# A change to a kernel

A Trainium2 kernel in raw Bass. Each change is traced through the code before it is run; then its result is given, and at the end why.

## The inputs

From the reference program:

~~~python
kernel_name = 'mk_macaron_d1_jaxref_r8_e076c8'
~~~

The reference program's inputs, by name, type and shape:

~~~text
L0_attn_hidden_states: float32 [8, 256, 256]
L0_attn_Wq: float32 [256, 192]
L0_attn_Wk: float32 [256, 192]
L0_attn_Wv: float32 [256, 384]
L0_attn_Wa: float32 [256, 6]
L0_attn_Wb: float32 [256, 6]
L0_attn_Wg: float32 [256, 384]
L0_attn_Wo: float32 [384, 256]
L0_attn_conv_wq: float32 [192, 4]
L0_attn_conv_wk: float32 [192, 4]
L0_attn_conv_wv: float32 [384, 4]
L0_attn_A_log: float32 [6]
L0_attn_dt_bias: float32 [6]
L0_attn_norm_weight: float32 [64]
L0_ffn_gate_w: float32 [8, 256]
L0_ffn_w1: float32 [8, 256, 176]
L0_ffn_w2: float32 [8, 176, 256]
L0_ffn_w3: float32 [8, 256, 176]
L0_ffn_sw1: float32 [256, 176]
L0_ffn_sw2: float32 [176, 256]
L0_ffn_sw3: float32 [256, 176]
~~~

## The kernel

This version passes the check below. Parts that the changes do not touch are left out, as marked.

~~~python
from contextlib import ExitStack
import concourse.bass as bass
from concourse import mybir
ALU = mybir.AluOpType
ACT = mybir.ActivationFunctionType
AX_X = mybir.AxisListType.X
F32 = mybir.dt.float32
F32R = mybir.dt.float32r
BF16 = mybir.dt.bfloat16
I32 = mybir.dt.int32
P = 128
B, T, D = 8, 256, 256
CH = 32
# ... lines 14 to 16 left out
NT = NG * NC
KD = D // P
NP = NT // 2
TOK = NT * P
E, HID = 8, 176
NE = E + 1
UP = 2 * HID
HH = HID // 2
# ... lines 25 to 27 left out
H, DK, DV = 6, 32, 64
QK, VD = H * DK, H * DV
FEAT = 2 * QK + VD
FM = FEAT // P
GAB = VD + 2 * H
KO = VD // P
INST = NT * H
IH = INST // 32
SENT = (6, 3, 3)
assert sum(SENT) * 8 == INST
TAPS = 4
PAD = TAPS - 1
EARLY = 2
POOL_ROWS = 3
EPS = 1e-5
GTOK = NC * P
GX = 2 * GTOK // P + E - 1
NX = NG * GX
MAXT = GTOK // P
TOP = 2
XR, YR, GR = 4, 4, 8
XS = 3
ZW = GX * D // 4
FRONT = 12
JOBS = ([("sh", n) for n in range(FRONT)] + [("ex", x) for x in range(NX)]
        + [("sh", n) for n in range(FRONT, NT)])
NJ = len(JOBS)
EXJ = [q for q, (kind, _) in enumerate(JOBS) if kind == "ex"]
FIRST = [EXJ[g * GX] for g in range(NG)]
LAST = [EXJ[g * GX + GX - 1] for g in range(NG)]
POS1 = 4
PAIRS = E // 2
PP = 3
LOWS, LOWV = PP, PAIRS - PP + 1
def of_kind(kind, q):
    return sum(k == kind for k, _ in JOBS[:q + 1])
def used(total, ring, r):
    return (total - r + ring - 1) // ring
def shared_at(n):
    return [i for kind, i in JOBS if kind == "sh"].index(n) + 1
C_ID, C_TRI, C_STR, C_BLK = 0, P, 2 * P, 3 * P
C_INC = 4 * P
C_NST = C_INC + CH
C_TIE = C_NST + CH
C_TWO = C_TIE + E * E
C_ONE = C_TWO + E
C_LT = C_ONE + E
C_UPTO = C_LT + P
C_FULL = C_UPTO + E * E
C_SLOT = C_FULL + MAXT
C_ALL = C_SLOT + GX + 1
def constants(np):
    c = np.zeros((P, C_ALL), np.float32)
    p = np.arange(P)
    same = p[:, None] // CH == p[None, :] // CH
    c[:, C_ID:C_ID + P] = np.eye(P)
# ... lines 84 to 98 left out
def macaron(nc, x, wq, wk, wv, wg, wa, wb, wo, cwq, cwk, cwv, a_log, dt_bias, nw, gate_w,
# ... lines 100 to 103 left out
    def at(name, off, shape, dt=F32):
        n = 4
        for s in shape[1:]:
            n *= s
        assert off + n <= room, (name, off + n, room)
        return nc.alloc_sbuf_tensor_at(name, shape, dt, offset=base + off)
# ... lines 110 to 112 left out
    xres = at("xres", 0, [P, NT, D])
    xhi = at("xhi", 16 * KB, [P, KD, TOK], F32R)
    xlo = at("xlo", 32 * KB, [P, KD, TOK], F32R)
    xres = at("xres", 0, [P, NT, D])
# ... lines 117 to 119 left out
    ident = at("ident", o, [P, C_ALL])
    o += 4 * C_ALL
    stats = at("stats", o, [P, NT, 6])
    o += 4 * NT * 6
    moments = at("moments", o, [P, NT, 2])
    o += 4 * NT * 2
    vareps = at("vareps", o, [P, NT])
    o += 4 * NT
    stdev = at("stdev", o, [P, NT])
    o += 4 * NT
    rstd = at("rstd", o, [P, NT])
    o += 4 * NT
    offset = at("offset", o, [P, NT])
    o += 4 * NT
    cw = at("cw", o, [P, FM, TAPS])
    o += 4 * FM * TAPS
    alog, dtb = at("alog", o, [P, H]), at("dtb", o + 32, [P, H])
    o += 64
    nwt = at("nwt", o, [P, 1])
    o += 32
    gr = at("gr", o, [P, KD, E])
# ... lines 141 to 146 stand in the diff
    FA = XN + 4 * 4 * D
    triu = ident[:, C_TRI:C_TRI + P]
    strict = ident[:, C_STR:C_STR + P]
    blocks = ident[:, C_BLK:C_BLK + P]
    incl = ident[:, C_INC:C_INC + CH]
    nstrict = ident[:, C_NST:C_NST + CH]
    tie = ident[:, C_TIE:C_TIE + E * E]
    upto = ident[:, C_UPTO:C_UPTO + E * E].rearrange("p (a b) -> p a b", a=E)
    W13B = 4 * NE * KD * UP
    W2B = 4 * NE * 2 * D
    ffn = []
    for f in range(2):
        t = {}
        t["w13h"] = at(f"w13h_{f}", F, [P, NE, KD, UP], F32R)
        t["w13l"] = at(f"w13l_{f}", F + W13B, [P, NE, KD, UP], F32R)
        t["w2h"] = at(f"w2h_{f}", F + 2 * W13B, [HH, NE, 2, D], F32R)
        t["w2l"] = at(f"w2l_{f}", F + 2 * W13B + W2B, [HH, NE, 2, D], F32R)
        t["r13"] = at(f"r13_{f}", F + W13B if f == 0 else 16 * KB, [P, NE, KD, UP])
        t["r2"] = at(f"r2_{f}", F + 2 * W13B + W2B, [HH, NE, 2, D])
# ... lines 166 to 171 stand in the diff
                                ("less", [P, NG, NC, E], F32), ("m01", [P, NG, NC, TOP, E], F32),
                                ("mt", [P, NG, NC, TOP, E], F32), ("s01", [P, NG, NC, TOP], F32),
                                ("den", [P, NG, NC], F32), ("rden", [P, NG, NC], F32),
                                ("full", [P, NG, E, MAXT], F32), ("tiles", [P, NG, E], F32),
                                ("run", [P, NG, E, E], F32), ("ends", [P, NG, E], F32),
                                ("starts", [P, NG, E], F32), ("posb", [P, NG, NC, E], F32),
                                ("own", [P, NG, GX, E], F32), ("owned", [P, NG, GX], F32),
                                ("owner", [P, NG, 32], I32), ("posi", [P, NG, NC * TOP], I32),
                                ("c01", [P, NG, NC, TOP], F32), ("chosen", [P, NG, NC + 1, E], BF16),
                                ("before_b", [P, P], BF16), ("ones_b", [P, P], BF16)):
            if name == "owner":
                r = (r + 63) // 64 * 64
            t[name] = at(f"{name}_{f}", r, shape, dt)
            n = 2 if dt == BF16 else 4
            for d in shape[1:]:
                n *= d
            if name == "xin" and f == 0:
                zero = at("zero", r, [P, ZW])
                assert 4 * ZW <= 4 * XR * D + 4 * XS * KD * P
            if name == "yg":
                assert n >= 4 * NG * NC * E * E
# ... lines 193 to 199 left out
    wo_r = at("wo_r", o, [P, KO, D])
    AEND = o + 4 * KO * D
# ... lines 202 to 206 left out
    woh = at("woh", o, [P, KO, D], F32R)
    wol = at("wol", o + 4 * KO * D, [P, KO, D], F32R)
    o += 8 * KO * D
# ... lines 210 to 213 left out
    wgabh = at("wgabh", o, [P, KD, GAB], F32R)
    wgabl = at("wgabl", o + 4 * KD * GAB, [P, KD, GAB], F32R)
    o += 8 * KD * GAB
    cb = at("cb", o, [P, 2, B, PAD + T])
    o += 8 * B * (PAD + T)
    YS = o
    ysum0 = at("ysum0", YS, [P, B, T])
    y = at("y", o + 4 * B * T, [P, NG, NC, NQ, CH])
    o += 8 * B * T
    assert o <= FEND, (o, FEND)
    SL = 4 * INST * CH
    assert 12 * KD * FEAT >= SL and 2 * SL <= 8 * KD * (FEAT + GAB) + 4 * B * (PAD + T)
    dec = at("dec", BR, [P, INST, CH])
    kT = at("kT", BR + SL, [P, NT, QK])
    qgT = at("qgT", BR + 2 * SL, [P, NT, QK])
    kb = at("kb", YS, [P, NT // 2, QK])
    tt = at("tt", BR + 3 * SL, [P, INST, CH])
    assert o >= BR + 4 * SL
    ab = at("ab", o, [P, NT, 2 * H])
    o += 4 * NT * 2 * H
# ... lines 234 to 242 stand in the diff
    SB = 4 * NG * VD
    dlt, tmpS, tmpR = (at(n, TL + i * SB, [P, NG, VD]) for i, n in enumerate(["dlt", "tmpS", "tmpR"]))
    osq = tmpR
    assert 4 * IH * 256 <= SB
    tmpU = at("tmpU", TL, [P, IH, 256])
    tmpP = at("tmpP", TL + SB, [P, IH, POOL_ROWS * CH])
    oh = at("oh", TL + 3 * SB, [P, NG, KO, P], F32R)
    ol = at("ol", TL + 4 * SB, [P, NG, KO, P], F32R)
    R = at("R", XN, [P, NG, VD])
    rhsd = at("rhsd", TL, [P, INST, CH])
    ltn = at("ltn", TL, [P, INST, CH])
    sqs = [at("sq0", XN, [P, NT // 2, P]), at("sq1", TL + 4 * TOK, [P, NT // 2, P])]
    ysums = [ysum0, at("ysum1", TL, [P, B, T])] * (FM // 2)
    ysums[FM - 1] = at("ysum5", 40 * KB, [P, B, T])
    o = TL + 5 * SB
    assert o >= TL + SL
    kq = at("kq", 16 * KB, [P, 2, NT, QK])
    X = at("X", 16 * KB, [P, IH, CH, CH])
    U = at("U", 16 * KB + SL, [P, IH, CH, CH])
    S = at("S", 42 * KB, [P, 2, NG, VD])
    ps = ctx.enter_context(nc.psum_tensor("ps", [P, 8, 512], F32))
    sorted_x = [nc.dram_tensor(f"sorted_x{g}", [GX * P, D], F32, kind="Internal").ap() for g in range(NG)]
    sorted_y = [nc.dram_tensor(f"sorted_y{g}", [GX * P, D], F32, kind="Internal").ap() for g in range(NG)]
    tri_out = nc.dram_tensor("tri_out", [NQ, INST, CH, CH], F32, kind="Internal").ap()
    inv_in = nc.dram_tensor("inv_in", [NQ, INST, CH, CH], F32, kind="Internal").ap()
    names = (
        "x_in0 x_in1 const_in rw_sh rw_sd rw_p0 rw_p1 rw_p2 rw_p3 rw_2 rgate rattn small_in x_out0 x_out1 tri_w tri_r inv_w inv_a inv_r "
# ... lines 270 to 276 stand in the diff
        "u_init row_ok inv_ok "
        "r_ok R_ok d_ok dlt_ok o_ok o_ev su_ok S_ok "
        "ost_ok osd_ok on_ok ot_ok oh_ok ol_ok wo_ok wo_ev").split()
    s = {n: sem(n) for n in names + [f"xin{r}" for r in range(XR)] + [f"yst{r}" for r in range(YR)]
         + [f"yg{r}" for r in range(GR)]}
    def gview(r):
        return r.rearrange("p (c b t) -> p c b t", c=TPC, b=NQ)
    def acc3(pe, dst, lh, ll, rh, rl, start, stop, **kw):
        pe.matmul(dst, ll, rh, start=start, stop=False, **kw)
        pe.matmul(dst, lh, rl, start=False, stop=False, **kw)
        return pe.matmul(dst, lh, rh, start=False, stop=stop, **kw)
    block = ctx.enter_context(nc.Block())
    def evicted(f, q):
        if JOBS[q][0] == "ex":
            return s["y_ok"], NX * f + of_kind("ex", q)
        return s["sh_ok"], NT * f + of_kind("sh", q)
    @block.sync
    def _(sp):
        def load_up(f, e0, e1, sm):
            t = ffn[f]
            for k in range(KD):
                r = slice(k * P, (k + 1) * P)
                for w, sw, c in ((w1, sw1, slice(0, HID)), (w3, sw3, slice(HID, UP))):
# ... lines 300 to 304 left out
        def load_shared_down(f, sm):
            for k in range(2):
                sp.dma_start(ffn[f]["r2"][:, E, k, :], sw2[k * HH:(k + 1) * HH, :]).then_inc(s[sm], 16)
        def load_down(f):
            for k in range(2):
                sp.dma_start(ffn[f]["r2"][:, 0:E, k, :],
                             w2[:, k * HH:(k + 1) * HH, :].rearrange("e p d -> p e d")).then_inc(s["rw_2"], 16)
# ... lines 312 to 315 left out
        def clear_sorted(g):
            sp.wait_ge(s["zero_ok"], 1)
            rows = sorted_x[g].rearrange("(p r) d -> p (r d)", p=P)
            for i in range(GX * D // ZW):
                sp.dma_start(rows[:, i * ZW:(i + 1) * ZW], zero[:, :]).then_inc(s[f"zeroed{g}"], 16)
        def sorted_tiles(f):
            def load(i):
# ... lines 323 to 327 left out
                if i >= XR:
                    sp.wait_ge(s["t1_ok"], NX * f + i - XR + 1)
                sp.dma_start(ffn[f]["xin"][:, i % XR, :],
                             sorted_x[g][j * P:(j + 1) * P, :]).then_inc(s[f"xin{i % XR}"], 16)
            def store(i):
                g, j = divmod(i, GX)
                sp.wait_ge(s["y_ok"], NX * f + i + 1)
# ... lines 335 to 341 left out
        sp.dma_start(ident[:, :], consts[:, :]).then_inc(s["const_in"], 16)
# ... lines 343 to 408 left out
        for n in range(0, NT, 2):
            g, c = divmod(n, NC)
            sp.wait_ge(s["cmb_ok"], NT + n + 2)
# ... lines 412 to 417 left out
    def _(pe):
        def layernorm(ph, g):
            if ph == 0 and g == 0:
                pe.wait_ge(s["const_in"], 16)
            for n in range(g * NC, (g + 1) * NC):
# ... lines 423 to 427 left out
                for k in range(KD):
                    mm = pe.transpose(ps[:, m % 4, k * 2 * P + (n % 2) * P:k * 2 * P + (n % 2) * P + P],
                                      xn[:, src, k * P:(k + 1) * P], ident[:, C_ID:C_ID + P])
                mm.then_inc(s["tr_ok"], 1)
        def scores(f, g):
            if g == 0:
                pe.wait_ge(s["wgt_lo"], 1)
            for c in range(NC):
# ... lines 436 to 439 left out
                for k in range(KD):
                    mm = acc3(pe, ps[:, 4 + g, 256 + c * E:256 + (c + 1) * E], xhi[:, k, tok], xlo[:, k, tok],
                              gh[:, k, :], gl[:, k, :], k == 0, k == KD - 1, skip_group_check=True)
            mm.then_inc(s["sc_ok"], 1)
        def positions(f, g):
# ... lines 445 to 451 left out
            for n in range(NC):
                later = NC - n
                mm = pe.matmul(ps[:, 4 + g, 320 + (n + 1) * E:320 + (NC + 1) * E].rearrange("p (n e) -> p n e", e=E),
                               t["ones_b"][:, :], chosen[:, g, n:n + 1, :].broadcast_to((P, later, E)),
                               start=False, stop=(n == NC - 1), skip_group_check=True)
            mm.then_inc(s["pos_ok"], 1)
        def feed_forward(f):
            t = ffn[f]
            expert = {}
            def turn_in(q):
                x_ = JOBS[q][1]
                pe.wait_ge(s[f"xin{x_ % XR}"], 16 * (used(NX, XR, x_ % XR) * f + x_ // XR + 1))
                if x_ >= 2:
                    pe.wait_ge(s["xl_ok"], NX * f + x_ - 1)
                for k in range(KD):
                    mm = pe.transpose(ps[:, 2 + x_ % 2, k * P:(k + 1) * P], t["xin"][:, x_ % XR, k * P:(k + 1) * P],
                                      ident[:, C_ID:C_ID + P])
                mm.then_inc(s["t1_ok"], 1)
            def up(q):
                kind, i = JOBS[q]
                if q == 0:
                    pe.wait_ge(s["wlo_sh"], 2 * f + 1)
                if q in FIRST[:1]:
                    pe.wait_ge(s["wlo_p"], LOWS * f + PP)
                    pe.wait_ge(s["wlo_v"], LOWV * f + PAIRS - PP)
                if q >= 2:
                    pe.wait_ge(s["a_ok"], NJ * f + q - 1)
                dst = ps[:, q % 2, 0:UP]
                if kind == "sh":
                    pe.wait_ge(s["xlo_ok"], NP * 2 * f + i // 2 + 1)
                    tok = slice(i * P, (i + 1) * P)
                    for k in range(KD):
                        mm = acc3(pe, dst, xhi[:, k, tok], xlo[:, k, tok], t["w13h"][:, E, k, :], t["w13l"][:, E, k, :],
                                  k == 0, k == KD - 1)
                else:
                    pe.wait_ge(s["xl_ok"], NX * f + i + 1)
                    e = bass.ds(expert[i], 1)
                    for k in range(KD):
                        mm = acc3(pe, dst, t["xh"][:, i % XS, k, :], t["xl"][:, i % XS, k, :],
                                  t["w13h"][:, e, k, :].rearrange("p o c -> p (o c)"),
# ... lines 492 to 503 stand in the diff
                if q == 0:
                    pe.wait_ge(s["wlo_sh"], 2 * f + 2)
# ... lines 506 to 511 stand in the diff
                dst = ps[:, 6 + q % 2, 0:D]
                for k in range(2):
                    if kind == "sh":
                        wh, wl = t["w2h"][:, E, k, :], t["w2l"][:, E, k, :]
                    else:
                        e = bass.ds(expert[i], 1)
                        wh = t["w2h"][:, e, k, :].rearrange("p o c -> p (o c)")
# ... lines 519 to 525 stand in the diff
                    if q == FIRST[g] - 1:
                        pe.wait_ge(s["owner_ok"], NG * f + g + 1)
                        _, regs = nc.values_load_multi_w_load_instructions(
                            t["owner"][0:1, g, 0:GX], engines=[pe.engine], min_val=0, max_val=E - 1,
                            skip_runtime_bounds_check_because="a count of experts, cut off at the last one on VectorE")
                        expert.update({g * GX + j: v for j, v in enumerate(regs)})
                if q < NJ:
# ... lines 533 to 542 stand in the diff
            job = [0]
            def bank():
                n = job[0]
                job[0] += 1
                if n >= 4:
                    pe.wait_ge(s["pj_ev"], n - 3)
                return n % 4
            def features(m):
                for ch in range(NCHUNK):
                    n = bank()
                    c = slice(ch * CHUNK, (ch + 1) * CHUNK)
                    f = slice(m * P, (m + 1) * P)
                    for k in range(KD):
                        mm = acc3(pe, ps[:, n, :], wqkvh[:, k, f], wqkvl[:, k, f], xhi[:, k, c], xlo[:, k, c],
                                  k == 0, k == KD - 1)
                    mm.then_inc(s["pj_ok"], 1)
            def gate_tiles(r):
                for i in range(4 * r, 4 * r + 4):
                    n = bank()
                    c = slice(i * P, (i + 1) * P)
                    for k in range(KD):
                        mm = acc3(pe, ps[:, n, 0:GAB], xhi[:, k, c], xlo[:, k, c], wgabh[:, k, :], wgabl[:, k, :],
                                  k == 0, k == KD - 1)
                    mm.then_inc(s["pj_ok"], 1)
            def turn(m):
                pe.wait_ge(s["conv_ok"], m + 1)
                for r in range(4):
                    if m > 0:
                        pe.wait_ge(s["tq_ev"], 4 * (m - 1) + r + 1)
                    for i in range(4):
                        g, c = divmod(4 * r + i, NC)
                        mm = pe.transpose(ps[:, 4 + r, i * P:(i + 1) * P],
                                          y[:, g, c, :, :].rearrange("p b t -> p (b t)"),
                                          ident[:, C_ID:C_ID + P])
                    mm.then_inc(s["tq_ok"], 1)
# ... lines 578 to 588 left out
        def decays():
            pe.wait_ge(s["pj_ev"], FM * NCHUNK + NT)
            pe.wait_ge(s["g_ok"], 1)
            gall = small["g"][:, :, :].rearrange("p n h -> p (n h)")
            for r, m in enumerate((triu, strict, blocks)):
                mm = pe.matmul(ps[:, 0, r * INST:(r + 1) * INST], m, gall, start=True, stop=True)
            mm.then_inc(s["cum_ok"], 1)
# ... lines 596 to 604 left out
        def grams(turn):
            pe.wait_ge(s["dec_ok"], INST * CH // 512)
            pe.wait_ge(s["ge_ok"], 1)
            for i in range(INST):
# ... lines 609 to 617 left out
                for q in range(NQ):
                    r = slice(CH * q, CH * q + CH)
                    mm = pe.matmul(ps[r, bank, (i % 8) * 2 * CH:(i % 8 + 1) * 2 * CH], kT[r, n, f], kq[r, :, n, f],
                                   start=True, stop=True)
                if i % 8 == 7:
                    mm.then_inc(s["gm_ok"], 1)
            turn(FM - 1)
        def chunk_steps():
# ... lines 626 to 636 left out
            def predict(c):
                pe.wait_ge(s["S_ok"], c)
                for g, h, r, v in each():
                    mm = pe.matmul(ps[r, g, v], kT[r, g * NC + c, h * DK:(h + 1) * DK], S[r, c % 2, g, v],
                                   start=True, stop=True)
                mm.then_inc(s["r_ok"], 1)
            def within(c):
                for g, h, r, v in each():
                    mm = pe.matmul(ps[r, 4 + g, v], dec[r, (g * NC + c) * H + h, :], dlt[r, g, v],
                                   start=(c == 0 and h == 0), stop=True, skip_group_check=True)
                mm.then_inc(s["o_ok"], 1)
            def turn(c):
                pe.wait_ge(s["on_ok"], c + 1)
                for g in range(NG):
                    if c > 0:
                        pe.wait_ge(s["wo_ev"], NG * (c - 1) + g + 1)
                    for k in range(KO):
                        mm = pe.transpose(ps[:, 6 + g, k * P:(k + 1) * P],
                                          qkv[:, g * NC + c, 2 * QK + k * P:2 * QK + (k + 1) * P],
                                          ident[:, C_ID:C_ID + P])
                    mm.then_inc(s["ot_ok"], 1)
            def deltas(c):
# ... lines 659 to 661 left out
                for g, h, r, v in each():
                    mm = pe.matmul(ps[r, 2 + g, v], tt[r, (g * NC + c) * H + h, :], R[r, g, v],
                                   start=True, stop=True)
                mm.then_inc(s["d_ok"], 1)
# ... lines 666 to 670 left out
            def update(c):
                for g, h, r, v in each():
                    mm = pe.matmul(ps[r, g, v], qkv[r, g * NC + c, QK + h * DK:QK + (h + 1) * DK],
                                   dlt[r, g, v], start=True, stop=True)
                mm.then_inc(s["su_ok"], 1)
            def project_out(c):
                for g in range(NG):
                    pe.wait_ge(s["ol_ok"], NG * c + g + 1)
                    for k in range(KO):
                        mm = acc3(pe, ps[:, 6 + g, 0:D], oh[:, g, k, :], ol[:, g, k, :],
                                  woh[:, k, :], wol[:, k, :], k == 0, k == KO - 1)
                    mm.then_inc(s["wo_ok"], 1)
# ... lines 683 to 715 left out
    def _(act):
        def layernorm(ph, g):
            if g == 0 and ph == 1:
                act.wait_ge(s["moe_ok"], 1)
# ... lines 720 to 737 left out
            for m in range(base // 2, base // 2 + NP // 2):
                act.wait_ge(s["tr_ok"], NT * ph + 2 * m + 2)
                act.copy(xhi[:, :, m * 2 * P:(m + 1) * 2 * P],
# ... lines 741 to 747 left out
        def high_shared_up(f):
            act.wait_ge(s["rw_sh"], 16 * 4 * (f + 1))
            act.copy(ffn[f]["w13h"][:, E, :, :], ffn[f]["r13"][:, E, :, :]).then_inc(s["whi_sh"], 1)
        def high_shared_down(f):
            act.wait_ge(s["rw_sd"], 16 * 2 * (f + 1))
            act.copy(ffn[f]["w2h"][:, E, :, :], ffn[f]["r2"][:, E, :, :]).then_inc(s["whi_sh"], 1)
        def high_pair(f, p):
            act.wait_ge(s[f"rw_p{p}"], 16 * 4 * (f + 1))
            es = slice(2 * p, 2 * p + 2)
            act.copy(ffn[f]["w13h"][:, es, :, :], ffn[f]["r13"][:, es, :, :]).then_inc(s["whi_p"], 1)
        def high_down(f):
            act.wait_ge(s["rw_2"], 32 * (f + 1))
            act.copy(ffn[f]["w2h"][:, 0:E, :, :], ffn[f]["r2"][:, 0:E, :, :]).then_inc(s["whi_2"], 1)
        def feed_forward(f):
            t = ffn[f]
            def silu(q):
                act.wait_ge(s["up_ok"], NJ * f + q + 1)
                if q >= 2:
                    act.wait_ge(s["a_ok"], NJ * f + q - 1)
                act.activation(t["sil"][:, q % 2, :], ps[:, q % 2, 0:HID], ACT.Silu).then_inc(s["silu_ok"], 1)
            def high_in(q):
                i = JOBS[q][1]
                act.wait_ge(s["t1_ok"], NX * f + i + 1)
                if i >= XS:
                    act.wait_ge(s["up_ok"], NJ * f + EXJ[i - XS] + 1)
# ... lines 773 to 778 stand in the diff
                act.copy(t["ah"][:, q % 2, :, :],
                         ps[0:HH, 4 + q % 2, 0:D].rearrange("p (k t) -> p k t", k=2)).then_inc(s["ah_ok"], 1)
            def result(q):
                i = JOBS[q][1]
                act.wait_ge(s["dn_ok"], NJ * f + q + 1)
                uses = used(NX, YR, i % YR) * f + i // YR
# ... lines 785 to 799 stand in the diff
                act.wait_ge(s["cmb_ok"], NT + n + 2)
                for q in range(1, NQ, 2):
                    act.dma_start(out[g * NQ + q, c * CH:(c + 2) * CH].rearrange("(c t) d -> t c d", t=CH),
                                  xres[CH * q:CH * q + CH, n:n + 2, :]).then_inc(s["x_out1"], 16)
        def project():
            act.wait_ge(s["rattn"], 16 * 13)
            act.wait_ge(s["moe_ok"], 1)
            act.copy(wqkvh[:, :, :], wqkv_r[:, :, :]).then_inc(s["attn_hi"], 1)
            act.copy(wgabh[:, :, :], wgab_r[:, :, :]).then_inc(s["attn_hi"], 1)
        def convolve():
            act.wait_ge(s["wo_sc"], 1)
            act.copy(woh[:, :, :], wo_r[:, :, :]).then_inc(s["wo_sc"], 1)
            act.wait_ge(s["small_in"], 16 * 11)
            act.wait_ge(s["cbz"], 1)
            def silu_turned(m):
                for r in range(4):
                    act.wait_ge(s["tq_ok"], 4 * m + r + 1)
                    act.activation(qkv[:, 4 * r:4 * r + 4, m * P:(m + 1) * P],
                                   ps[:, 4 + r, :].rearrange("p (n f) -> p n f", n=4),
                                   ACT.Silu).then_inc(s["tq_ev"], 1)
            job = [0]
            def features(m):
                for ch in range(NCHUNK):
# ... lines 823 to 829 left out
                    act.copy(cb[:, m % 2, g * NQ:(g + 1) * NQ, t0:t0 + TPC * CH].rearrange(
# ... lines 831 to 837 left out
            def gate_tiles(r):
                for i in range(4 * r, 4 * r + 4):
# ... lines 840 to 843 left out
                    act.copy(ab[:, i, :], ps[:, n % 4, VD:GAB]).then_inc(s["pj_ev"], 1)
# ... lines 845 to 852 left out
            def decay_and_beta():
                act.wait_ge(s["z_ok"], 1)
                act.activation(small["ez"][:, :, :], small["az"][:, :, :], ACT.Exp, scale=-1.0).then_inc(s["ez_ok"], 1)
                act.activation(small["eb"][:, :, :], ab[:, :, H:2 * H], ACT.Exp, scale=-1.0).then_inc(s["ez_ok"], 1)
                act.activation(alog[:, :], alog[:, :], ACT.Exp).then_inc(s["ez_ok"], 1)
                act.wait_ge(s["w_ok"], 1)
                act.activation(small["lnw"][:, :, :], small["w"][:, :, :], ACT.Ln).then_inc(s["lnw_ok"], 1)
# ... lines 860 to 883 left out
        def chunk_steps():
            flat = "p n h -> p (n h)"
            def outputs(c):
                act.wait_ge(s["o_ok"], c + 1)
                act.wait_ge(s["R_ok"], c + 1)
                for g in range(NG):
                    e = act.copy(qkv[:, g * NC + c, 2 * QK:FEAT], ps[:, 4 + g, 0:VD])
                e.then_inc(s["o_ev"], 1)
            def high(c):
                for g in range(NG):
                    act.wait_ge(s["ot_ok"], NG * c + g + 1)
                    if c > 0:
                        act.wait_ge(s["wo_ok"], NG * (c - 1) + g + 1)
                    act.copy(oh[:, g, :, :].rearrange("p k t -> p (k t)"),
                             ps[:, 6 + g, 0:KO * P]).then_inc(s["oh_ok"], 1)
            def deltas(c):
                act.wait_ge(s["d_ok"], c + 1)
                act.copy(dlt[:, :, :], ps[:, 2:4, 0:VD]).then_inc(s["dlt_ok"], 1)
            def deviation(c):
                cs = slice(c * NG * H, (c + 1) * NG * H)
                act.wait_ge(s["ost_ok"], c + 1)
                act.activation(small["ostd"][:, :, :].rearrange(flat)[:, cs],
                               small["orms"][:, :, :].rearrange(flat)[:, cs], ACT.Sqrt).then_inc(s["osd_ok"], 1)
            for c in range(NC + 2):
                if 0 < c <= NC:
                    outputs(c - 1)
                if c >= 2:
                    high(c - 2)
                if c < NC:
                    deltas(c)
                if 0 < c <= NC:
# ... lines 915 to 920 stand in the diff
        sigmoid(0, 0)
        high_pair(0, 0)
        high_pair(0, 1)
        high_pair(0, 2)
        layernorm(0, 1)
        sigmoid(0, 1)
        high_pair(0, 3)
        high_down(0)
        feed_forward(0)
        project()
        layernorm(1, 0)
        layernorm(1, 1)
        convolve()
        chunk_steps()
        act.wait_ge(s["ot_ok"], NT)
        act.wait_ge(s["on_ok"], NC)
        high_shared_up(1)
        for p in range(PAIRS):
            high_pair(1, p)
        act.wait_ge(s["wo_ev"], NT)
        high_shared_down(1)
# ... lines 942 to 949 left out
    def _(pool):
        def constants_for_positions(f):
# ... lines 952 to 954 left out
            pool.tensor_copy(t["before_b"][:, :], ident[:, C_LT:C_LT + P]).then_inc(s["init_ok"], 1)
        def low_shared(f):
            t = ffn[f]
            for i, (w, r) in enumerate((("w13", "r13"), ("w2", "r2"))):
                pool.wait_ge(s["whi_sh"], 2 * f + i + 1)
                pool.tensor_tensor(t[w + "l"][:, E, :, :], t[r][:, E, :, :], t[w + "h"][:, E, :, :].bitcast(F32),
                                   ALU.subtract).then_inc(s["wlo_sh"], 1)
        def low_pair(f, p):
            t = ffn[f]
            pool.wait_ge(s["whi_p"], PAIRS * f + p + 1)
            for e in (2 * p, 2 * p + 1):
                ins = pool.tensor_tensor(t["w13l"][:, e, :, :], t["r13"][:, e, :, :], t["w13h"][:, e, :, :].bitcast(F32),
                                         ALU.subtract)
# ... lines 968 to 977 left out
        def gather(f, g):
# ... lines 979 to 981 left out
            for n in range(NC):
                for k in range(TOP):
                    slot = (g * NC + n) * TOP + k
                    if slot >= GR:
                        pool.wait_ge(s["cmb_ok"], NT * f + (slot - GR) // TOP + 1)
# ... lines 987 to 990 left out
        def attention():
            pool.wait_ge(s["moe_ok"], 1)
            pool.memset(cb[:, :, :, 0:PAD], 0.0).then_inc(s["cbz"], 1)
            pool.wait_ge(s["attn_hi"], 2)
            pool.tensor_tensor(wqkvl[:, :, :], wqkv_r[:, :, :], wqkvh[:, :, :].bitcast(F32),
                               ALU.subtract).then_inc(s["attn_lo"], 1)
            pool.tensor_tensor(wgabl[:, :, :], wgab_r[:, :, :], wgabh[:, :, :].bitcast(F32),
                               ALU.subtract).then_inc(s["attn_lo"], 1)
            pool.wait_ge(s["wo_sc"], 2)
            pool.tensor_tensor(wol[:, :, :], wo_r[:, :, :], woh[:, :, :].bitcast(F32),
                               ALU.subtract).then_inc(s["wo_sc"], 1)
# ... lines 1002 to 1004 left out
            gall = small["g"][:, :, :].rearrange("p n h -> p (n h)")
# ... lines 1006 to 1037 left out
            pool.tensor_tensor(vv, vv, small["beta"][:, :, :].unsqueeze(3).broadcast_to((P, NT, H, DV)),
# ... lines 1039 to 1059 left out
        pool.wait_ge(s["const_in"], 16)
        constants_for_positions(0)
        pool.wait_ge(s["wgt_hi"], 1)
        pool.tensor_tensor(gl[:, :, :], gr[:, :, :], gh[:, :, :].bitcast(F32), ALU.subtract).then_inc(s["wgt_lo"], 1)
# ... lines 1064 to 1082 left out
    def _(v):
# ... lines 1084 to 1101 left out
        def layernorm(ph, g):
# ... lines 1103 to 1107 left out
            def normal(n):
                if ph == 1 and n >= 4:
                    v.wait_ge(s["tr_ok"], NT * ph + n - 3)
                v.tensor_scalar(xn[:, n % 4 if ph == 1 else n, :], xres[:, n, :], moments[:, n, 0:1], rstd[:, n:n + 1],
                                ALU.subtract, ALU.mult).then_inc(s["xn_even"], 1)
# ... lines 1113 to 1115 left out
            for m in range(base // 2, base // 2 + NP // 2):
# ... lines 1117 to 1120 left out
                v.tensor_tensor(xlo[:, :, c], ps[:, m % 4, :].rearrange("p (k t) -> p k t", k=KD),
                                xhi[:, :, c].bitcast(F32), ALU.subtract).then_inc(s["xlo_ok"], 1)
        def low_pair(f, p):
# ... lines 1124 to 1126 left out
            v.tensor_tensor(t["w13l"][:, es, :, :], t["r13"][:, es, :, :], t["w13h"][:, es, :, :].bitcast(F32),
                            ALU.subtract).then_inc(s["wlo_v"], 1)
        def low_down(f):
            t = ffn[f]
            v.wait_ge(s["whi_2"], f + 1)
            v.tensor_tensor(t["w2l"][:, 0:E, :, :], t["r2"][:, 0:E, :, :], t["w2h"][:, 0:E, :, :].bitcast(F32),
                            ALU.subtract).then_inc(s["wlo_v"], 1)
        def route(f, g):
# ... lines 1135 to 1138 left out
            pick = ident[:, C_TWO:C_TWO + E].unsqueeze(1).broadcast_to((P, NC, E))
            pick1 = ident[:, C_ONE:C_ONE + E].unsqueeze(1).broadcast_to((P, NC, E))
# ... lines 1141 to 1147 left out
            link(v.tensor_tensor(rank, rank, less, ALU.subtract))
# ... lines 1149 to 1151 left out
            link(v.tensor_tensor(m01[:, :, 1, :], mt[:, :, 0, :], m01[:, :, 0, :], ALU.subtract))
# ... lines 1153 to 1159 left out
                                        op0=ALU.mult, op1=ALU.mult))
            v.wait_ge(s["pos_ok"], NG * f + g + 1)
            rows = ps[:, 4 + g, 320:320 + NC * E].rearrange("p (n e) -> p n e", e=E)
            total = ps[:, 4 + g, 320 + NC * E:320 + (NC + 1) * E]
            link(v.tensor_tensor(t["full"][:, g], total.unsqueeze(2).broadcast_to((P, E, MAXT)),
                                 ident[:, C_FULL:C_FULL + MAXT].unsqueeze(1).broadcast_to((P, E, MAXT)), ALU.is_gt))
            link(v.tensor_reduce(t["tiles"][:, g], t["full"][:, g], AX_X, ALU.add))
            link(v.tensor_tensor(t["run"][:, g], upto, t["tiles"][:, g].unsqueeze(1).broadcast_to((P, E, E)), ALU.mult))
            link(v.tensor_reduce(t["ends"][:, g], t["run"][:, g], AX_X, ALU.add))
            link(v.tensor_tensor(t["starts"][:, g], t["ends"][:, g], t["tiles"][:, g], ALU.subtract))
            link(v.scalar_tensor_tensor(out=t["posb"][:, g], in0=t["starts"][:, g].unsqueeze(1).broadcast_to((P, NC, E)),
                                        scalar=float(P), in1=rows, op0=ALU.mult, op1=ALU.add))
            link(v.tensor_tensor(mt, m01, t["posb"][:, g].unsqueeze(2).broadcast_to((P, NC, TOP, E)), ALU.mult))
            link(v.tensor_reduce(t["s01"][:, g], mt, AX_X, ALU.add))
            v.tensor_copy(t["posi"][:, g, :], t["s01"][:, g].rearrange("p n k -> p (n k)")).then_inc(s["posi_ok"], 1)
            link(v.tensor_tensor(t["own"][:, g], ident[:, C_SLOT:C_SLOT + GX].unsqueeze(2).broadcast_to((P, GX, E)),
                                 t["ends"][:, g].unsqueeze(1).broadcast_to((P, GX, E)), ALU.is_gt))
            link(v.tensor_reduce(t["owned"][:, g], t["own"][:, g], AX_X, ALU.add))
            v.tensor_scalar(t["owner"][:, g, 0:GX], t["owned"][:, g], float(E - 1), None, ALU.min).then_inc(s["owner_ok"], 1)
        def feed_forward(f):
            t = ffn[f]
# ... lines 1181 to 1187 stand in the diff
                i = JOBS[q][1]
                v.wait_ge(s["xh_ok"], NX * f + i + 1)
                if i >= XS:
                    v.wait_ge(s["up_ok"], NJ * f + EXJ[i - XS] + 1)
# ... lines 1192 to 1202 stand in the diff
                v.scalar_tensor_tensor(out=xres[:, n, :], in0=ps[:, 6 + q % 2, 0:D], scalar=0.5, in1=xres[:, n, :],
                                       op0=ALU.mult, op1=ALU.add).then_inc(s["sh_ok"], 1)
            def combine(n):
                g, c = divmod(n, NC)
                v.wait_ge(s["sh_ok"], NT * f + shared_at(n))
                for k in range(TOP):
                    slot = (n * TOP + k) % GR
                    v.wait_ge(s[f"yg{slot}"], 16 * (used(NT * TOP, GR, slot) * f + n * TOP // GR + 1))
                    ins = v.scalar_tensor_tensor(out=xres[:, n, :], in0=t["yg"][:, slot, :], scalar=t["c01"][:, g, c, k:k + 1],
                                                 in1=xres[:, n, :], op0=ALU.mult, op1=ALU.add)
                    if k == 0:
                        link(ins)
                ins.then_inc(s["cmb_ok"], 1)
                if f == 0:
                    v.wait_ge(s["cmb_ok"], n + 1)
# ... lines 1218 to 1232 stand in the diff
                    if q == LAST[0] + 8 + 2 * n:
                        combine(n)
            for n in range(NC, NT):
                combine(n)
            v.wait_ge(s["cmb_ok"], NT * (f + 1))
            v.sem_inc(s["moe_ok"], 1)
        def convolve():
            m_ = small
            def tap(m, i):
                link(v.scalar_tensor_tensor(out=ysums[m][:, :, :], in0=cb[:, m % 2, :, i:i + T],
                                            scalar=cw[:, m, i:i + 1], in1=ysums[m][:, :, :],
                                            op0=ALU.mult, op1=ALU.add))
            def taps(m):
                v.wait_ge(s["tap_ok"], m + 1)
                v.wait_ge(s["cbz"], 1)
                for i in range(1, PAD):
                    tap(m, i)
            def last_tap(m):
                if m > 0:
                    v.wait_ge(s["tq_ok"], 4 * m)
                for b in range(B):
# ... lines 1254 to 1267 left out
            def softplus_in():
# ... lines 1269 to 1273 left out
                v.scalar_tensor_tensor(out=m_["az"][:, :, :], in0=m_["z"][:, :, :], scalar=-1.0,
                                       in1=m_["z"][:, :, :], op0=ALU.mult, op1=ALU.max).then_inc(s["z_ok"], 1)
            def softplus_mid():
                v.wait_ge(s["ez_ok"], 3)
                link(v.tensor_scalar(m_["w"][:, :, :], m_["ez"][:, :, :], 1.0, None, ALU.add))
                v.tensor_scalar(m_["isone"][:, :, :], m_["w"][:, :, :], 1.0, None, ALU.is_equal).then_inc(s["w_ok"], 1)
                link(v.tensor_scalar(m_["eb"][:, :, :], m_["eb"][:, :, :], 1.0, None, ALU.add))
                v.reciprocal(m_["beta"][:, :, :], m_["eb"][:, :, :]).then_inc(s["beta_ok"], 1)
            def decay():
                v.wait_ge(s["lnw_ok"], 1)
                v.wait_ge(s["w_ok"], 1)
                v.tensor_tensor(m_["lnw"][:, :, :], m_["lnw"][:, :, :], m_["isone"][:, :, :], ALU.add)
                link(v.scalar_tensor_tensor(out=m_["w"][:, :, :], in0=m_["w"][:, :, :], scalar=-1.0,
                                            in1=m_["isone"][:, :, :], op0=ALU.add, op1=ALU.add))
                link(v.reciprocal(m_["w"][:, :, :], m_["w"][:, :, :]))
                link(v.tensor_tensor(m_["lnw"][:, :, :], m_["lnw"][:, :, :], m_["ez"][:, :, :], ALU.mult))
                link(v.tensor_tensor(m_["lnw"][:, :, :], m_["lnw"][:, :, :], m_["w"][:, :, :], ALU.mult))
                link(v.scalar_tensor_tensor(out=m_["sp"][:, :, :], in0=m_["z"][:, :, :], scalar=0.0,
                                            in1=m_["lnw"][:, :, :], op0=ALU.max, op1=ALU.add))
# ... lines 1293 to 1312 left out
            for r in range(2):
# ... lines 1314 to 1320 left out
                v.tensor_tensor(kb[:, :, :].rearrange("p n (h d) -> p n h d", h=H), k4,
                                small["beta"][:, half, :].unsqueeze(3).broadcast_to((P, NT // 2, H, DK)),
# ... lines 1323 to 1342 left out
        def from_start():
# ... lines 1344 to 1348 left out
            link(v.tensor_tensor(small["bG"][:, :, :], small["beta"][:, :, :], G4, ALU.mult))
# ... lines 1350 to 1366 left out
        def chunk_steps():
# ... lines 1368 to 1370 left out
            def residues(c):
# ... lines 1372 to 1376 left out
                bg = small["bG"][:, c:NT:NC, :].unsqueeze(3).broadcast_to((P, NG, H, DV))
                link(v.tensor_tensor(tmpR[:, :, :].rearrange(heads, h=H),
                                     ps[:, 0:2, 0:VD].rearrange(heads, h=H), bg, ALU.mult))
                v.tensor_tensor(R[:, :, :], vb, tmpR[:, :, :], ALU.subtract).then_inc(s["R_ok"], 1)
# ... lines 1381 to 1385 left out
            def low(c):
                for g in range(NG):
                    v.wait_ge(s["oh_ok"], NG * c + g + 1)
                    v.tensor_tensor(ol[:, g, :, :].rearrange("p k t -> p (k t)"), ps[:, 6 + g, 0:KO * P],
                                    oh[:, g, :, :].rearrange("p k t -> p (k t)").bitcast(F32),
                                    ALU.subtract).then_inc(s["ol_ok"], 1)
            def mean_square(c):
                cs = slice(c * NG * H, (c + 1) * NG * H)
                ov = qkv[:, c:NT:NC, 2 * QK:FEAT]
                rms = small["orms"][:, :, :].rearrange(flat)[:, cs]
# ... lines 1396 to 1406 left out
            def normalize(c):
                ov = qkv[:, c:NT:NC, 2 * QK:FEAT]
                ov4 = ov.rearrange(heads, h=H)
                std = small["ostd"][:, :, :].rearrange(flat)[:, c * NG * H:(c + 1) * NG * H]
# ... lines 1411 to 1415 left out
            def residual(c):
                for g in range(NG):
                    n = g * NC + c
                    v.wait_ge(s["wo_ok"], NG * c + g + 1)
                    v.tensor_tensor(xres[:, n, :], xres[:, n, :], ps[:, 6 + g, 0:D], ALU.add).then_inc(s["wo_ev"], 1)
# ... lines 1421 to 1473 left out
def kernel(**inputs):
# ... lines 1475 to 1491 left out
    args.append(nc.dram_tensor("out_0_dram", (B, T, D), _mybir.dt.float32, kind="ExternalOutput").ap())
# ... lines 1493 to 1495 left out
~~~

## The check

Each version is built for the chip and then run in the instruction-level simulator with its race detector on. The run must end, and the outputs must be finite and agree with the reference within bounds. A version can fail by a data race, a semaphore race, a deadlock, NaN or inf, wrong values, a read of memory that it has not written, or a refusal by the build. The simulator fills memory that was never written with NaN and refuses most reads of bytes that still belong to an earlier tile.

## Change 1, to the kernel above

~~~diff
--- before.py
+++ after.py
@@ -141,6 +141,8 @@
     gh = at("gh", o + 4 * KD * E, [P, KD, E], F32R)
     gl = at("gl", o + 8 * KD * E, [P, KD, E], F32R)
     o += 12 * KD * E
+    ident_r = at("ident_r", o, [P, P], F32R)
+    o += 4 * P
     XN = (o + 63) // 64 * 64
     xn = at("xn", XN, [P, NT, D])
     F = XN + 4 * NT * D
@@ -166,6 +168,7 @@
         r = F + 2 * W13B + 2 * W2B
         for name, shape, dt in (("xin", [P, XR, D], F32), ("xh", [P, XS, KD, P], F32R), ("xl", [P, XS, KD, P], F32R),
                                 ("sil", [P, 2, HID], F32), ("a", [P, 2, HID], F32),
+                                ("th", [P, 2, HID], F32R), ("tl", [P, 2, HID], F32R),
                                 ("ah", [HH, 2, 2, P], F32R), ("al", [HH, 2, 2, P], F32R),
                                 ("ysb", [P, YR, D], F32), ("yg", [P, GR, D], F32),
                                 ("sc", [P, NG, NC, E], F32), ("rank", [P, NG, NC, E], F32),
@@ -234,9 +237,11 @@
     ss_qk = at("ss_qk", o, [P, NT, 2 * H])
     o += 4 * NT * 2 * H
     small = {}
-    for n in ["z", "az", "ez", "w", "lnw", "isone", "sp", "g", "eb", "beta", "bG", "orms", "ostd"]:
+    for n in ["z", "az", "ez", "w", "lnw", "isone", "sp", "g", "eb", "beta"]:
         small[n] = at("sm_" + n, o, [P, NT, H])
         o += 4 * NT * H
+    for n, dead in (("bG", 5), ("orms", 3), ("ostd", 2)):
+        small[n] = at("sm_" + n, o - 4 * NT * H * dead, [P, NT, H])
     ge = at("ge", o, [P, 3, INST])
     o += 12 * INST
     TL = o
@@ -270,7 +275,7 @@
         "init_ok zero_ok zeroed0 zeroed1 whi_sh whi_p whi_2 wlo_sh wlo_p wlo_v wgt_hi wgt_lo attn_hi attn_lo wo_sc "
         "st_ok ln_var ln_sd offset_ok xn_even xn_odd tr_ok xhi_ok xlo_ok "
         "sc_ok sig_ok chosen_ok pos_ok posi_ok owner_ok disp0 disp1 "
-        "t1_ok xh_ok xl_ok up_ok silu_ok a_ok t2_ok ah_ok al_ok dn_ok y_ok sh_ok cmb_ok moe_ok "
+        "t1_ok xh_ok xl_ok up_ok silu_ok a_ok idr_ok th_ok tl_ok t2_ok ah_ok al_ok dn_ok y_ok sh_ok cmb_ok moe_ok "
         "cbz pj_ok pj_ev tap_ok conv_ok tq_ok tq_ev dch "
         "sq_ok l2_ss l2_sd unit_ok q_unit z_ok ez_ok w_ok lnw_ok g_ok beta_ok "
         "cum_ok ge_ok rhsd_ok dec_ok kb_ok qk_ok kT_ok qT_ok mask_ok gm_ok gm_ev scaled_ok kE_ok "
@@ -492,12 +497,16 @@
                                   t["w13l"][:, e, k, :].rearrange("p o c -> p (o c)"), k == 0, k == KD - 1)
                 mm.then_inc(s["up_ok"], 1)
             def turn_hidden(q):
-                pe.wait_ge(s["a_ok"], NJ * f + q + 1)
+                if q == 0:
+                    pe.wait_ge(s["idr_ok"], 1)
+                pe.wait_ge(s["tl_ok"], NJ * f + q + 1)
                 if q >= 2:
+                    pe.wait_ge(s["ah_ok"], NJ * f + q - 1)
                     pe.wait_ge(s["al_ok"], NJ * f + q - 1)
-                for k in range(2):
-                    mm = pe.transpose(ps[0:HH, 4 + q % 2, k * P:(k + 1) * P], t["a"][:, q % 2, k * HH:(k + 1) * HH],
-                                      ident[:, C_ID:C_ID + P])
+                for i, part in enumerate(("th", "tl")):
+                    for k in range(2):
+                        mm = pe.matmul(ps[0:HH, 4 + q % 2, (2 * i + k) * P:(2 * i + k + 1) * P],
+                                       t[part][:, q % 2, k * HH:(k + 1) * HH], ident_r[:, :], start=True, stop=True)
                 mm.then_inc(s["t2_ok"], 1)
             def down(q):
                 kind, i = JOBS[q]
@@ -506,6 +515,7 @@
                 if q in FIRST[:1]:
                     pe.wait_ge(s["wlo_p"], LOWS * f + LOWS)
                     pe.wait_ge(s["wlo_v"], LOWV * f + LOWV)
+                pe.wait_ge(s["ah_ok"], NJ * f + q + 1)
                 pe.wait_ge(s["al_ok"], NJ * f + q + 1)
                 if q >= 2:
                     pe.wait_ge(*evicted(f, q - 2))
@@ -519,7 +529,7 @@
                         wl = t["w2l"][:, e, k, :].rearrange("p o c -> p (o c)")
                     mm = acc3(pe, dst, t["ah"][:, q % 2, k, :], t["al"][:, q % 2, k, :], wh, wl, k == 0, k == 1)
                 mm.then_inc(s["dn_ok"], 1)
-            for q in range(NJ + 2):
+            for q in range(NJ + 3):
                 if q == POS1:
                     positions(f, 1)
                 for g in range(NG):
@@ -533,10 +543,10 @@
                     up(q)
                 if q + 2 < NJ and JOBS[q + 2][0] == "ex":
                     turn_in(q + 2)
-                if 1 <= q <= NJ:
-                    turn_hidden(q - 1)
-                if q >= 2:
-                    down(q - 2)
+                if 2 <= q <= NJ + 1:
+                    turn_hidden(q - 2)
+                if q >= 3:
+                    down(q - 3)
         def project():
             pe.wait_ge(s["xlo_ok"], 2 * NP)
             pe.wait_ge(s["attn_lo"], 2)
@@ -773,6 +783,11 @@
                 act.copy(t["xh"][:, i % XS, :, :],
                          ps[:, 2 + i % 2, 0:D].rearrange("p (k t) -> p k t", k=KD)).then_inc(s["xh_ok"], 1)
             def high_hidden(q):
+                act.wait_ge(s["a_ok"], NJ * f + q + 1)
+                if q >= 2:
+                    act.wait_ge(s["t2_ok"], NJ * f + q - 1)
+                act.copy(t["th"][:, q % 2, :], t["a"][:, q % 2, :]).then_inc(s["th_ok"], 1)
+            def high_turned(q):
                 act.wait_ge(s["t2_ok"], NJ * f + q + 1)
                 if q >= 2:
                     act.wait_ge(s["dn_ok"], NJ * f + q - 1)
@@ -785,15 +800,17 @@
                 if uses:
                     act.wait_ge(s[f"yst{i % YR}"], 16 * uses)
                 act.copy(t["ysb"][:, i % YR, :], ps[:, 6 + q % 2, 0:D]).then_inc(s["y_ok"], 1)
-            for q in range(NJ + 2):
+            for q in range(NJ + 3):
                 if q < NJ:
                     silu(q)
                 if q + 2 < NJ and JOBS[q + 2][0] == "ex":
                     high_in(q + 2)
                 if 1 <= q <= NJ:
                     high_hidden(q - 1)
-                if q >= 2 and JOBS[q - 2][0] == "ex":
-                    result(q - 2)
+                if 2 <= q <= NJ + 1:
+                    high_turned(q - 2)
+                if q >= 3 and JOBS[q - 3][0] == "ex":
+                    result(q - 3)
         def store_results():
             for n in range(0, NT, 2):
                 g, c = divmod(n, NC)
@@ -915,6 +932,8 @@
                     deviation(c - 1)
         act.wait_ge(s["rgate"], 32)
         act.copy(gh[:, :, :], gr[:, :, :]).then_inc(s["wgt_hi"], 1)
+        act.wait_ge(s["const_in"], 16)
+        act.copy(ident_r[:, :], ident[:, C_ID:C_ID + P]).then_inc(s["idr_ok"], 1)
         layernorm(0, 0)
         high_shared_up(0)
         high_shared_down(0)
@@ -1181,7 +1200,8 @@
             def product(q):
                 v.wait_ge(s["silu_ok"], NJ * f + q + 1)
                 if q >= 2:
-                    v.wait_ge(s["t2_ok"], NJ * f + q - 1)
+                    v.wait_ge(s["th_ok"], NJ * f + q - 1)
+                    v.wait_ge(s["tl_ok"], NJ * f + q - 1)
                 v.tensor_tensor(t["a"][:, q % 2, :], t["sil"][:, q % 2, :], ps[:, q % 2, HID:UP],
                                 ALU.mult).then_inc(s["a_ok"], 1)
             def low_in(q):
@@ -1192,11 +1212,17 @@
                 v.tensor_tensor(t["xl"][:, i % XS, :, :], ps[:, 2 + i % 2, 0:D].rearrange("p (k t) -> p k t", k=KD),
                                 t["xh"][:, i % XS, :, :].bitcast(F32), ALU.subtract).then_inc(s["xl_ok"], 1)
             def low_hidden(q):
-                v.wait_ge(s["ah_ok"], NJ * f + q + 1)
+                v.wait_ge(s["th_ok"], NJ * f + q + 1)
+                if q >= 2:
+                    v.wait_ge(s["t2_ok"], NJ * f + q - 1)
+                v.tensor_tensor(t["tl"][:, q % 2, :], t["a"][:, q % 2, :], t["th"][:, q % 2, :].bitcast(F32),
+                                ALU.subtract).then_inc(s["tl_ok"], 1)
+            def low_turned(q):
+                v.wait_ge(s["t2_ok"], NJ * f + q + 1)
                 if q >= 2:
                     v.wait_ge(s["dn_ok"], NJ * f + q - 1)
-                v.tensor_tensor(t["al"][:, q % 2, :, :], ps[0:HH, 4 + q % 2, 0:D].rearrange("p (k t) -> p k t", k=2),
-                                t["ah"][:, q % 2, :, :].bitcast(F32), ALU.subtract).then_inc(s["al_ok"], 1)
+                v.tensor_copy(t["al"][:, q % 2, :, :],
+                              ps[0:HH, 4 + q % 2, D:2 * D].rearrange("p (k t) -> p k t", k=2)).then_inc(s["al_ok"], 1)
             def add_shared(q):
                 n = JOBS[q][1]
                 v.wait_ge(s["dn_ok"], NJ * f + q + 1)
@@ -1218,15 +1244,17 @@
                     e = v.bn_stats(stats[:, n, :], xres[:, n, :])
                     if c == NC - 1:
                         e.then_inc(s["st_ok"], 1)
-            for q in range(NJ + 2):
+            for q in range(NJ + 3):
                 if q < NJ:
                     product(q)
                 if q + 2 < NJ and JOBS[q + 2][0] == "ex":
                     low_in(q + 2)
                 if 1 <= q <= NJ:
                     low_hidden(q - 1)
-                if q >= 2 and JOBS[q - 2][0] == "sh":
-                    add_shared(q - 2)
+                if 2 <= q <= NJ + 1:
+                    low_turned(q - 2)
+                if q >= 3 and JOBS[q - 3][0] == "sh":
+                    add_shared(q - 3)
                 if q == 2:
                     route(f, 1)
                 for n in range(NC):
~~~

### Trace

1. Hunks in order.
 - SBUF: `ident_r` adds 512 B before XN; `th`, `tl` add 1408 B each per f.
 - `bG`, `orms`, `ostd` move onto older `small` slots.
 - Semaphores `idr_ok`, `th_ok`, `tl_ok` appear.
 - PE `turn_hidden` becomes four F32R matmuls into bank 4+q%2, columns 0:512; it waits on `tl_ok`, `ah_ok`, `al_ok`. `down` also waits on `ah_ok`. The PE loop runs to NJ+3, with turn at q-2 and down at q-3.
 - ACT: `high_hidden` writes `th`; new `high_turned` writes `ah` from columns 0:256; result at q-3; `ident_r` is written after `const_in`.
 - DVE: `product` waits on `th_ok` and `tl_ok`; `low_hidden` writes `tl`; `low_turned` copies columns 256:512 to `al`; add_shared at q-3.

2. Sizes. B*T/P gives NT = 16, with NG = 2 and NC = 8. GX = 16+7 = 23, NX = 46, NJ = 62. EXJ runs 12 to 57. Growth is small (512+2816 less 1152 in another region) and the definition of `room` is left out, so no total is formed.

3. Are the aliases in `small` live? The list is z, az, ez, w, lnw, isone, sp, g, eb, beta. Five back is `isone`, three back is `g`, two back is `eb`. `isone` is last read in `decay`; `eb` is last read by the reciprocal that makes beta. `bG` comes in `from_start`, `orms` and `ostd` in the chunk steps. `g` is also read on Pool through `gall`, whose body is left out. The printed lines show no overlap in time.

4. Are the new matmuls legal? The stationary `t[part][:, q%2, k*HH:(k+1)*HH]` is [128, 88], the moving `ident_r` is [128, 128], the output [88, 128] in fp32. Both operands are F32R written by ACT or DVE. The four outputs fill 4*128*4 = 2048 B, exactly one bank. `ident_r` is written before `idr_ok` rises, and `if q == 0: pe.wait_ge(s["idr_ok"], 1)` precedes the first use.

5. Ring reuse of `a`, `th`, `tl`. product(2) overwrites a[0] after `th_ok` >= 1 and `tl_ok` >= 1, so both readers have finished. high_hidden(2) overwrites th[0] after `t2_ok` >= 1; tl[0] has the same wait. `tl_ok` q+1 implies `th_ok` q+1, because low_hidden waits on it, so PE sees `th` as well. These close.

6. Does the pipeline start?
 - PE iteration 2 runs up(2), which needs `a_ok` 1, then turn_hidden(0), which needs `tl_ok` 1 from DVE iteration 1.
 - ACT iteration 2 runs high_turned(0).
 - DVE iteration 2 runs product(2), low_hidden(1), low_turned(0), then `route(f, 1)`.
 - PE iteration 3 runs up(3) (`a_ok` 2), turn_hidden(1) (`tl_ok` 2), down(0) (`al_ok` 1). All of these increments come before route in DVE order, so PE reaches iteration 4.
 - At the tail, q = 63 runs turn_hidden(61) and q = 64 runs down(61), with matching trips on ACT and DVE. No cycle appears.

7. What else lives in banks 4 and 5? Scores use `ps[:, 4 + g, 256 + c*E ...]`, columns 256:320. `positions` writes from `320 + (n + 1) * E` to `320 + (NC + 1) * E` = 392, and route reads 320:392. The old hidden transposes stopped at column 256, so they were disjoint. The low half now occupies columns 256:512, on rows 0:88.

8. Can the group 0 values be damaged? The outer call order is partly left out. Route(f, 1)'s own reads are safe from turn_hidden(3), the next bank 5 write: it waits for `tl_ok` 4, from DVE iteration 4, after route in DVE iteration 2. Its PSUM reads come before linked operations.

9. Can `positions(f, 1)` damage the hidden values? Trace bank 5.
 - PE iteration 3: turn_hidden(1) writes bank 5, columns 0:512, then `t2_ok` reaches 2.
 - PE iteration 4, first statement: `if q == POS1: positions(f, 1)`, POS1 = 4. It writes bank 5, columns 328:392 at least, over all partitions. The lines that might write columns 320:328 are left out.
 - DVE iteration 2: route(f, 1) contains `v.wait_ge(s["pos_ok"], NG * f + g + 1)`, so DVE cannot pass until those matmuls finish.
 - DVE iteration 3: only now low_turned(1) copies `ps[0:HH, 5, D:2*D]` into al[1].
 So the low half of job 1 is overwritten before its only read on every schedule. Columns 328:384 are tokens 72 to 127 of half k=0, and 384:392 are tokens 0 to 7 of half k=1.

10. Does a wait stop this? In PE iteration 4, down(1) and its `al_ok` wait come after positions. down(0) in iteration 3 asks for `al_ok` 1 only. Before the change down(1) stood in iteration 3 and the hidden data kept to columns 0:256; both protections are gone. The order is fixed, so these bytes alone make no data race: PE writes both in order and `pos_ok` orders the DVE read.

11. Size of the error. The overwriting values are counts formed from `ones_b` and `chosen`, whole numbers that can run into tens or hundreds, where a rounding remainder near zero belonged. down(1) multiplies al[1] with `w2h`, and add_shared adds half of that to `xres[:, 1, :]`. It happens for f = 0 and again for f = 1. The result is finite and far off.

12. Same-bank accesses. low_turned no longer waits for `ah_ok`; ACT reads columns 0:256 and DVE reads 256:512 of one bank, both after `t2_ok` alone. The Trainium skill's PSUM page says that two engines in one bank and quadrant collide, read with read included. ACT's high_turned(1) is also unordered with positions(f, 1) in bank 5. No byte overlaps; overlap in time is possible, not certain.

13. Remaining places. silu reuse is held by `a_ok`, `xh`/`xl` by `up_ok`, banks 6 and 7 by `evicted`. combine(0) at q = 34+8 = 42 needs shared job 0, added at q = 3. These hold.

14. Weighing. The overwrite of step 9 is certain on every schedule and gives finite wrong values. The bank conflict of step 12 depends on timing and on counting a whole bank as one memory; it is the main rival and would be met earlier. The forecast is wrong values.

Verdict before the run: it gives wrong values (chance of passing: 4 in 100).

### Result

The version failed with a data race.

~~~text
PsumBankConflict: PSUM bank conflict (core 0): DVE READ(ps) and the earlier Activation READ(ps) both use PSUM bank 4, partitions 0-31, and nothing orders them: the earlier instruction is Activation instruction #35 and engine DVE is only synchronized with Activation instructions through #34.
Prior Instruction I-10549 : ACT TensorCopy wait:S[t2_ok]>=1 out=[dt.float32r@ah_0_85_set:[[512, 88], [1, 256]]] in=[dt.float32@ps_set+2048:[[4096, 88], [1, 256]]]  update:S[ah_ok]++1
Current Instruction I-13428 : DVE TensorCopy wait:S[t2_ok]>=1 out=[dt.float32r@al_0_86_set:[[512, 88], [1, 256]]] in=[dt.float32@ps_set+2304:[[4096, 88], [1, 256]]]  update:S[al_ok]++1
~~~

## Trying a fix

Step 12 found this: in bank 4, ACT `high_turned(0)` reads from `ps_set+2048` and DVE `low_turned(0)` from `ps_set+2304`, both after `t2_ok`>=1 only. DVE must wait on `ah_ok`. Step 9's overwrite also needs mending: route one iteration later, positions after `al_ok`.

~~~diff
--- before.py
+++ after.py
@@ -532,4 +532,5 @@
             for q in range(NJ + 3):
                 if q == POS1:
+                    pe.wait_ge(s["al_ok"], NJ * f + POS1 - 2)
                     positions(f, 1)
                 for g in range(NG):
@@ -1219,5 +1220,5 @@
                                 ALU.subtract).then_inc(s["tl_ok"], 1)
             def low_turned(q):
-                v.wait_ge(s["t2_ok"], NJ * f + q + 1)
+                v.wait_ge(s["ah_ok"], NJ * f + q + 1)
                 if q >= 2:
                     v.wait_ge(s["dn_ok"], NJ * f + q - 1)
@@ -1256,5 +1257,5 @@
                 if q >= 3 and JOBS[q - 3][0] == "sh":
                     add_shared(q - 3)
-                if q == 2:
+                if q == 3:
                     route(f, 1)
                 for n in range(NC):
~~~

`ah_ok` orders the two reads. DVE iteration 3 copies job 1 before `route(f, 1)`, so `al_ok` 2 arrives and `positions` finds bank 5 free; `turn_hidden(3)` still waits for `tl_ok` 4, after route. The main risk is a deadlock: result x now follows `high_in` of x+5, while the left-out order of loads and stores on the sync queue may allow only x+4. The left-out first matmul of `positions` likely starts its group. Chance of passing: 62 in 100.

The patched version passed the check.

The run confirms that the three hunks together pass; none was tested alone, and the patched version was not run on a chip. The patch cures the fault. It gives up the overlap of the ACT and DVE reads and runs `route(f, 1)` one iteration later. The feared deadlock did not occur. The forecast guessed at the left-out sync order and at the first matmul of `positions`, marking both as uncertain.

## Why change 1 failed

The deciding rule is in the Trainium skill's PSUM page: two engines may not use one bank and quadrant at once, reads against reads included. Before the change `low_hidden` waited for `ah_ok`, because it subtracted `ah`; the plain copy no longer needs `ah`, and that wait went. The page measured colliding ScalarE and VectorE reads with mostly wrong data and status 1004, so the results on a chip can be wrong when the two reads overlap.

The trace in hindsight. Step 12 found the reported fault, and step 14 ranked it wrongly. Step 12 called the overlap "possible, not certain", and step 14 made the conflict depend on "counting a whole bank as one memory", although step 12 had cited the rule for bank and quadrant. A race detector asks for an ordering, and the printed waits give none. The conflict arises at job 0, before the job 1 overwrite that step 9 follows.

Step 9 describes a second fault, which no run showed by itself, because the first one stopped the failing version earlier. Its order holds up. Step 11 is too sure that the counts replace all of the data. The printed matmuls of `positions` use `start=False`, and the last `start=True` matmul of `turn_hidden(1)` leaves written bits set only in columns 384:512. Unless a left-out line changes the bits, the counts replace columns 328:384 but are added to the data in 384:392. Either way the values are wrong.

The patched version lacks this fault. With `if q == 3:` before `route(f, 1)`, DVE copies the low half of job 1 before it blocks on `pos_ok`, and PE waits for `al_ok` before `positions`. As that copy now follows `ah_ok`, this also removes step 12's clash between `high_turned(1)` and positions.

To carry over. When a rewrite replaces a subtraction by a plain copy out of PSUM, check whether the wait that the dropped operand required was also what kept two engines out of one bank and quadrant, even for reads of disjoint columns. Rank accesses of two engines to one bank and quadrant that no chain of waits orders as a certain report of the race detector.
